# A change to a kernel

A Trainium2 kernel in raw Bass. Each change is traced through the code before it is run; then its result is given, and at the end why.

## The kernel

This version passes the check below. Parts that the changes do not touch are left out, as marked.

~~~python
from contextlib import ExitStack
import numpy as np
import concourse.bass as bass
from concourse import mybir
ALU = mybir.AluOpType
ACT = mybir.ActivationFunctionType
AX = mybir.AxisListType
F32 = mybir.dt.float32
F32R = mybir.dt.float32r
BF16 = mybir.dt.bfloat16
P = 128
WARM_UP, WARM_GAP = 14, 16
BANK = 512
def gated_cross_attention_moe(
    nc, x, ctx, pos, g_xattn, g_ffn, wq, wkv, wout, bout,
    sw1, sb1, sw2, sb2, rw1, rb1, rw2, rb2, router_w, router_b, out,
):
    B, N, D = x.shape
    C = ctx.shape[2]
    HD = 8
    H = D // HD
    NT = B * N // P
    TB = N // P
    KD = D // P
    GH = 4
    HR = P // GH
    NG = H // GH
    GROUPS = B * NG
    TOK = B * N
    HALF = TOK // 2
    SCALE = float(1.0 / np.sqrt(np.float32(HD)))
    EPS = 1e-5
    NS, _, HID = sw1.shape
    NE = rw1.shape[0]
    TOPK = 6
    RT = NE * HID // P
    assert RT * P == NE * HID and HALF == BANK and C == P
    SFULL, SREST = divmod(NS * HID, P)
    SHT = SFULL + 1
    TILES = SHT + RT
    SB_ROW = RT
    R_MAX = 3 * HD
    with ExitStack() as keep:
        def sb(name, shape, dt=F32, where=keep):
            return where.enter_context(nc.sbuf_tensor(name, shape, dt))
        def sem(name):
            return keep.enter_context(nc.semaphore(name))
# ... lines 48 to 50 left out
        ident = sb("ident", [P, P])
# ... lines 52 to 60 left out
        rtw_sb = sb("rtw_sb", [P, KD, NE])
        rtb_sb = sb("rtb_sb", [P, NE])
# ... lines 63 to 69 left out
        early = ExitStack()
        def sa(name, shape, dt=F32):
            return sb(name, shape, dt, early)
        wq_sb = sa("wq_sb", [P, KD, D])
# ... lines 74 to 78 left out
        trig = sa("trig", [P, 2, NT, 4])
        cos8 = sa("cos8", [P, NT, 4, 2])
        sin8 = sa("sin8", [P, NT, 4, 2])
        xn = sa("xn", [P, B, TB, D])
        xnT = sa("xnT", [P, B, TB, KD, P])
        ctxT = sa("ctxT", [P, NT, P])
        rot1 = sa("rot1", [P, TB, D])
        rot2 = sa("rot2", [P, TB, D])
        qk32 = sa("qk32", [P, 2, TB, D])
        Qx = sa("Qx", [P, NT, H, HR], F32R)
        Kx = sa("Kx", [P, NT, H, HR], F32R)
        Vx = sa("Vx", [P, NT, H, HR])
        QK = [sa(f"QK{i}", [P, 2, N], F32R) for i in range(4)]
        Kd = [sa(f"Kd{i}", [P, GH, N], F32R) for i in range(4)]
        QT = [sa(f"QT{i}", [P, N], F32R) for i in range(2)]
        nmax = [sa(f"nmax{i}", [P, TB, GH]) for i in range(2)]
        probs = [sa(f"probs{i}", [P, TB, GH, N]) for i in range(2)]
        oT = [sa(f"oT{i}", [P, N]) for i in range(2)]
        rden = [sa(f"rden{i}", [P, TB, GH]) for i in range(2)]
        early.close()
        w1h = [sb(f"w1h{i}", [P, KD, P], F32R) for i in range(3)]
        w1l = [sb(f"w1l{i}", [P, KD, P], F32R) for i in range(3)]
        w2h = [sb(f"w2h{i}", [P, D], F32R) for i in range(3)]
        w2l = [sb(f"w2l{i}", [P, D], F32R) for i in range(3)]
        hot = sb("hot", [3 * NE, NE], BF16)
        owner = sb("owner", [3 * NE, RT * P], BF16)
# ... lines 105 to 113 left out
        hl = [sb(f"hl{i}", [P, TOK], F32R) for i in range(2)]
        xT32 = sb("xT32", [P, KD, TOK])
        xTh = sb("xTh", [P, KD, TOK], F32R)
        xTl = sb("xTl", [P, KD, TOK], F32R)
        late_names = dict(lg=[P, NT, NE], pr=[P, NT, NE], gt=[P, NT, NE], eq=[P, NT, NE], sel=[P, NT, NE])
        lg, pr, gt, eq, sel = (sb(n, s) for n, s in late_names.items())
        PAD = NE // 2
        cum = [sb(f"cum{i}", [P, NT, PAD + NE]) for i in range(2)]
        top8 = sb("top8", [P, NT, 8])
        red = sb("red", [P, 4, NT])
        gates = sb("gates", [P, NT, NE + NS])
        gparts = sb("gparts", [P, NT, 3, NE], BF16)
        gTf = sb("gTf", [NE + NS, TOK])
# ... lines 127 to 129 left out
        psum = keep.enter_context(nc.psum_tensor("psum", [P, 8, BANK], F32))
        banks = [psum[:, i, :] for i in range(8)]
        x_ld = [sem(f"x_ld{b}") for b in range(B)]
        w_ld = [sem(f"w_ld{c}") for c in range(2)]
        pos_ld, ctx_ld, wq_ld, wkv_ld, gate_ld, out_w_ld, bias_ld, b2_ld = (
            sem(n) for n in ("pos_ld", "ctx_ld", "wq_ld", "wkv_ld", "gate_ld", "out_w_ld", "bias_ld", "b2_ld"))
        ws_ld = sem("ws_ld")
        warm = sem("warm")
        b1_clear, ident_ok, pads_ok, pool_step = sem("b1_clear"), sem("ident_ok"), sem("pads_ok"), sem("pool_step")
        kd_clear, v_pads_ok = sem("kd_clear"), sem("v_pads_ok")
        dve_step, act_step = sem("dve_step"), sem("act_step")
        veps_ok, root_ok = sem("veps_ok"), sem("root_ok")
        ang_ok, trig_ok, xn_ok, xT_mm, xT_ok, cT_mm, cT_ok = (
            sem(n) for n in ("ang_ok", "trig_ok", "xn_ok", "xT_mm", "xT_ok", "cT_mm", "cT_ok"))
        q_mm, kv_mm, rot_ok, qkv_read, hi_ok, lo_ok, v_ok = (
            sem(n) for n in ("q_mm", "kv_mm", "rot_ok", "qkv_read", "hi_ok", "lo_ok", "v_ok"))
        t_mm, t_ok, s_mm, s_max, mhi_ok, m_ok, t2_mm, q2_ok, st_mm, exp_ok, pv_mm, o_ok, ot_mm, rd_ok, norm_ok = (
            sem(n) for n in ("t_mm", "t_ok", "s_mm", "s_max", "mhi_ok", "m_ok", "t2_mm", "q2_ok",
                             "st_mm", "exp_ok", "pv_mm", "o_ok", "ot_mm", "rd_ok", "norm_ok"))
        kd_ld = [sem(f"kd_ld{i}") for i in range(4)]
        aT_mm, aT_ok, pj_mm, xn2_ok, x2T_mm, x2T_ok, rt_mm, lg_ok, xh_ok, xl_ok, pj_ok, xb_ok = (
            sem(n) for n in ("aT_mm", "aT_ok", "pj_mm", "xn2_ok", "x2T_mm", "x2T_ok", "rt_mm", "lg_ok", "xh_ok", "xl_ok", "pj_ok", "xb_ok"))
        b1_mm, b1_ok, sub_ok, pexp_ok, gates_ok, gparts_ok, gT_mm, gTf_ok, gT3_ok, owner_ok = (
            sem(n) for n in ("b1_mm", "b1_ok", "sub_ok", "pexp_ok", "gates_ok", "gparts_ok", "gT_mm", "gTf_ok", "gT3_ok", "owner_ok"))
        half_ok, ws_hi, ws_ok, h_mm, g_mm, relu_ok, hg_ok, hh_ok, hl_ok, y_mm, act_sync, pool_sync = (
            sem(n) for n in ("half_ok", "ws_hi", "ws_ok", "h_mm", "g_mm", "relu_ok", "hg_ok", "hh_ok", "hl_ok", "y_mm", "act_sync", "pool_sync"))
        y_done, yb_mm, res_ok, stored = (sem(n) for n in ("y_done", "yb_mm", "res_ok", "stored"))
        yT_ok = [sem(f"yT_ok{half}") for half in range(2)]
        A_CT, A_XT, A_Q, A_B1 = banks[0:2], banks[6:8], banks[0:2], banks[7]
        A_KV = [psum[:, 2:4, :], psum[:, 4:6, :]]
        S_BANK, ST_BANK, O_BANK, T_BANK, T2_BANK = banks[0:2], banks[2:5], banks[5], banks[6], banks[7]
        C_AT, C_PJ, C_XT, C_RT = banks[0:2], banks[2:6], banks[6:8] + banks[0:2], banks[2]
        Y_BANK = banks[0:4]
        H_BANK, G_BANK = banks[4:6], banks[6:8]
        E_BANK = banks[4:8]
        xf = x.rearrange("b (t p) d -> p (b t) d", p=P)
        of = out.rearrange("b (t p) d -> p (b t) d", p=P)
        def rows_to_partitions(v, n):
            return v.partition_broadcast(n)
        block = keep.enter_context(nc.Block())
        @block.sync
        def _(sp):
# ... lines 172 to 175 left out
            sp.dma_start(wout_sb[:, :, :], wout.rearrange("(k p) n -> p k n", p=P)).then_inc(out_w_ld, 16)
            sp.dma_start(rtw_sb[:, :, :], router_w.rearrange("(k p) n -> p k n", p=P)).then_inc(out_w_ld, 16)
            sp.dma_start(bout_sb[:, :], rows_to_partitions(bout, P)).then_inc(out_w_ld, 16)
            sp.dma_start(rtb_sb[:, :], rows_to_partitions(router_b, P)).then_inc(out_w_ld, 16)
            sp.dma_start(b2_sb[0:NE, :], rb2).then_inc(b2_ld, 16)
            sp.dma_start(b2_sb[NE:NE + NS, :], sb2).then_inc(b2_ld, 16)
# ... lines 182 to 200 left out
            for c in range(2):
# ... lines 202 to 204 left out
                t0, t1 = c * RT // 2, (c + 1) * RT // 2
                sp.dma_start(w2[:, t0:t1, :], w2v[:, t0:t1, :]).then_inc(w_ld[c], 16)
            for b in range(B):
                sp.wait_ge(res_ok, b + 1)
# ... lines 209 to 211 left out
        def _(pool):
            steps = [0]
            def then(ins):
                steps[0] += 1
                ins.then_inc(pool_step, 1)
                pool.wait_ge(pool_step, steps[0])
            pool.memset(b1rows[:, :], 0.0).then_inc(b1_clear, 1)
            then(pool.memset(ident[:, :], 0.0))
            then(pool.affine_select(out=ident[:, :], in_=ident[:, :], compare_op=ALU.not_equal, fill=1.0,
                                    base=0, pattern=[[-1, P]], channel_multiplier=1))
            pool.tensor_copy(ident_b[:, :], ident[:, :]).then_inc(ident_ok, 1)
            pool.memset(Qx[:, :, :, R_MAX:HR].bitcast(F32), 0.0).then_inc(pads_ok, 1)
            for i in range(4):
                last = pool.memset(Kd[i][:, :, :].bitcast(F32), 0.0)
            last.then_inc(kd_clear, 1)
            pool.memset(Vx[:, :, :, HD + 1:HR], 0.0).then_inc(v_pads_ok, 1)
            pool.memset(Vx[:, :, :, HD:HD + 1], 1.0).then_inc(v_pads_ok, 1)
            for b in range(B):
                pool.wait_ge(hi_ok, 2 * b + 1)
                rows = slice(TB * b, TB * b + TB)
                q32, k32 = (qk32[:, n].rearrange("p t (h d) -> p t h d", d=HD) for n in range(2))
                pool.tensor_tensor(Kx[:, rows, :, 2 * HD:3 * HD], k32, Kx[:, rows, :, 0:HD], ALU.subtract).then_inc(lo_ok, 1)
                pool.wait_ge(hi_ok, 2 * b + 2)
                pool.tensor_tensor(Qx[:, rows, :, HD:2 * HD], q32, Qx[:, rows, :, 0:HD], ALU.subtract).then_inc(lo_ok, 1)
            pool.wait_ge(act_step, 2)
            pool.wait_ge(out_w_ld, 64)
            then(pool.tensor_scalar(bout_sb[:, :], bout_sb[:, :], gx[:, 0:1], None, ALU.mult))
            pool.wait_ge(xn_ok, NT)
            pool.tensor_tensor(x_sb[:, :, :], x_sb[:, :, :], bout_sb[:, :].unsqueeze(1).to_broadcast([P, NT, D]),
                               ALU.add).then_inc(xb_ok, 1)
            pool.wait_ge(q_mm, B)
            pool.wait_ge(kv_mm, NT)
            pool.wait_ge(rot_ok, 2 * B)
            then(pool.memset(hot[:, :], 0.0))
            for part in range(3):
                then(pool.affine_select(out=hot[:, :], in_=hot[:, :], compare_op=ALU.not_equal, fill=1.0,
                                        base=-NE * part, pattern=[[-1, NE]], channel_multiplier=1))
            pool.tensor_copy(owner[:, :].rearrange("p (e h) -> p e h", h=HID),
                             hot[:, :].unsqueeze(2).to_broadcast([3 * NE, NE, HID])).then_inc(owner_ok, 1)
            pool.wait_ge(ws_ld, 16 * (KD + 2))
            for t in range(SHT):
# ... lines 253 to 261 left out
            def shared_low_part(u):
                t, half = u // 2, u % 2
                rows = P if t < SFULL else SREST
                cols = slice(half * HALF, (half + 1) * HALF)
                pool.wait_ge(hh_ok, u + 1)
                pool.tensor_tensor(hl[t % 2][0:rows, cols], hr[half][0:rows, :], hh[t % 2][0:rows, cols],
                                   ALU.subtract).then_inc(hl_ok, 1)
            pool.wait_ge(norm_ok, GROUPS)
            pool.memset(gates[:, :, NE:NE + NS], 1.0 / NS).then_inc(half_ok, 1)
            for b in range(B):
                cols = slice(TB * b * P, TB * (b + 1) * P)
                pool.wait_ge(xh_ok, b + 1)
                pool.tensor_tensor(xTl[:, :, cols], xT32[:, :, cols], xTh[:, :, cols], ALU.subtract).then_inc(xl_ok, 1)
            for u in range(2 * SHT):
                shared_low_part(u)
            for c in range(2):
                pool.wait_ge(w_ld[c], 16 * (KD + 1))
                with pool.Fori(c * RT // 4, (c + 1) * RT // 4) as it:
# ... lines 280 to 298 left out
        def _(act):
# ... lines 300 to 305 left out
            def square_root(n, tiles):
                act.wait_ge(veps_ok, n)
                act.activation(root[:, tiles], veps[:, tiles], ACT.Sqrt).then_inc(root_ok, 1)
            def evacuate(b):
                act.wait_ge(xT_mm, b + 1)
                act.activation(xnT[:, b], A_XT[b % 2].rearrange("p (t k q) -> p t k q", t=TB, k=KD), ACT.Copy).then_inc(xT_ok, 1)
            for c in range(2):
                act.wait_ge(cT_mm, c + 1)
                act.activation(ctxT[:, c * NT // 2:(c + 1) * NT // 2, :], A_CT[c].rearrange("p (t q) -> p t q", q=P),
                               ACT.Copy).then_inc(cT_ok, 1)
            square_root(1, slice(0, NT))
            def read_values(b):
                act.wait_ge(kv_mm, TB * (b + 1))
                for t in range(TB):
                    act.activation(Vx[:, TB * b + t, :, 0:HD], A_KV[b % 2][:, t, D:2 * D].rearrange("p (h d) -> p h d", d=HD),
                                   ACT.Copy).then_inc(v_ok, 1)
            def evacuate_t(i):
                act.wait_ge(t_mm, i + 1)
                if i >= 4:
                    act.wait_ge(s_mm, 4 * (i - 3))
                    act.wait_ge(kd_ld[i % 4], 64 * (i // 4))
                act.activation(QK[i % 4][:, :, :], T_BANK[:, :].rearrange("p (a n) -> p a n", a=2), ACT.Copy).then_inc(t_ok, 1)
            def high_parts(b):
                rows = slice(TB * b, TB * b + TB)
                q32, k32 = (qk32[:, n].rearrange("p t (h d) -> p t h d", d=HD) for n in range(2))
                act.wait_ge(rot_ok, 2 * b + 1)
                act.activation(Kx[:, rows, :, 0:HD], k32, ACT.Copy).then_inc(hi_ok, 1)
                act.activation(Kx[:, rows, :, HD:2 * HD], k32, ACT.Copy)
                act.wait_ge(rot_ok, 2 * b + 2)
                act.activation(Qx[:, rows, :, 0:HD], q32, ACT.Copy).then_inc(hi_ok, 1)
                act.activation(Qx[:, rows, :, 2 * HD:3 * HD], q32, ACT.Copy).then_inc(qkv_read, 1)
            read_values(0)
            read_values(1)
# ... lines 339 to 345 left out
            act.dma_start(w2s[0:SREST, SFULL, :], sflat2[SFULL * P:NS * HID, :]).then_inc(ws_ld, 16)
            for b in range(B):
                high_parts(b)
                if b + 2 < B:
                    read_values(b + 2)
                    evacuate(b + 2)
                if b == B - 2:
                    evacuate_t(0)
                    evacuate_t(1)
            act.wait_ge(gate_ld, 32)
            act.activation(gx[:, :], gx[:, :], ACT.Tanh).then_inc(act_step, 1)
            act.activation(gf[:, :], gf[:, :], ACT.Tanh).then_inc(act_step, 1)
            def exponentials(g, n):
                kt, hp = n // 2, n % 2
                if n == 0 and g >= 2:
                    act.wait_ge(pv_mm, 2 * (g - 1))
                act.wait_ge(st_mm, 4 * g + n + 1)
                act.activation(probs[g % 2][:, kt, 2 * hp:2 * hp + 2, :],
                               ST_BANK[(4 * g + n) % 3][:, :].rearrange("p (h q) -> p h q", h=2),
                               ACT.Exp, scale=SCALE).then_inc(exp_ok, 1)
            def step(i):
                g = i - 1
                if 0 <= g < GROUPS:
                    act.wait_ge(t2_mm, g + 1)
                    if g >= 2:
                        act.wait_ge(st_mm, 4 * (g - 1))
                    act.activation(QT[g % 2][:, :], T2_BANK[:, 0:N], ACT.Copy).then_inc(q2_ok, 1)
                if i + 2 < GROUPS:
                    evacuate_t(i + 2)
# ... lines 375 to 377 left out
                if 0 <= i - 2 < GROUPS:
                    act.wait_ge(pv_mm, 2 * (i - 1))
                    if i - 2 >= 2:
                        act.wait_ge(ot_mm, i - 3)
                    act.activation(oT[i % 2][:, :], O_BANK[:, 0:N], ACT.Copy).then_inc(o_ok, 1)
                if 0 <= g < GROUPS:
                    exponentials(g, 2)
# ... lines 385 to 388 left out
            for b in range(B):
                act.wait_ge(aT_mm, b + 1)
                act.activation(attnT[:, b], C_AT[b % 2].rearrange("p (t k q) -> p t k q", t=TB, k=KD),
                               ACT.Copy).then_inc(aT_ok, 1)
            square_root(2, slice(0, NT))
            def second_rows(b):
                act.wait_ge(x2T_mm, b + 1)
                cols = slice(TB * b * P, TB * (b + 1) * P)
                act.activation(xT32[:, :, cols].rearrange("p k (t q) -> p k t q", t=TB),
                               C_XT[b].rearrange("p (t k q) -> p k t q", t=TB, k=KD), ACT.Copy).then_inc(x2T_ok, 1)
            def second_rows_high(b):
                cols = slice(TB * b * P, TB * (b + 1) * P)
                act.wait_ge(x2T_ok, b + 1)
                act.activation(xTh[:, :, cols], xT32[:, :, cols], ACT.Copy).then_inc(xh_ok, 1)
            for b in range(B):
                second_rows(b)
            for b in range(B):
                second_rows_high(b)
            act.wait_ge(sub_ok, 1)
            act.activation(pr[:, :, :], lg[:, :, :], ACT.Exp).then_inc(pexp_ok, 1)
            act.wait_ge(b1_ok, 2)
            def relu_static(u):
                t, half = u // 2, u % 2
# ... lines 412 to 420 left out
                act.activation(hh[t % 2][0:rows, half * HALF:(half + 1) * HALF], hr[half][0:rows, :],
                               ACT.Copy).then_inc(hh_ok, 1)
            for u in range(2 * SHT):
                relu_static(u)
            for n, half in enumerate((1, 0)):
                act.wait_ge(gT_mm, n + 2)
                act.activation(gTf[:, half * HALF:(half + 1) * HALF], G_BANK[half][0:NE + NS, :],
                               ACT.Copy).then_inc(gTf_ok, 1)
            with act.Fori(0, RT // 2) as it:
                for j in range(2):
# ... lines 431 to 437 left out
            for half in range(2):
                act.wait_ge(y_done, half + 1)
                act.activation(yT[:, 0, half * HALF:(half + 1) * HALF], Y_BANK[half][:, :], ACT.Copy).then_inc(yT_ok[half], 1)
        @block.vector
        def _(dve):
            steps = [0]
            def then(ins):
                steps[0] += 1
                ins.then_inc(dve_step, 1)
                dve.wait_ge(dve_step, steps[0])
            TWO_PI = 2 * np.pi
            C1 = float(np.float32(6.28125))
            C2 = float(np.float32(TWO_PI - 6.28125))
            ROUND = float(1.5 * 2 ** 23)
            PI_BELOW = float(np.nextafter(np.float32(np.pi), np.float32(0)))
# ... lines 453 to 467 left out
            def statistics(first, n):
                for t in range(first, first + n):
                    ins = dve.bn_stats(stats[:, t, :], x_sb[:, t, :])
                return ins
            roots = [0]
            def inverse_deviation(first, n):
                rows = slice(first, first + n)
                for t in range(first, first + n):
                    ins = dve.bn_aggr(mv[:, t, :], stats[:, t, :])
                then(ins)
                dve.tensor_scalar(veps[:, rows], mv[:, rows, 1], EPS, None, ALU.add).then_inc(veps_ok, 1)
                roots[0] += 1
                dve.wait_ge(root_ok, roots[0])
                then(dve.reciprocal(rstd[:, rows], root[:, rows]))
                then(dve.tensor_tensor(newton[:, rows], rstd[:, rows], rstd[:, rows], ALU.mult))
                then(dve.tensor_tensor(newton[:, rows], newton[:, rows], veps[:, rows], ALU.mult))
                then(dve.tensor_scalar(newton[:, rows], newton[:, rows], -0.5, 1.5, ALU.mult, ALU.add))
                then(dve.tensor_tensor(rstd[:, rows], rstd[:, rows], newton[:, rows], ALU.mult))
            def normalise_rows(b, dst, done):
                for t in range(TB):
                    n = TB * b + t
                    dve.tensor_scalar(dst[:, t, :], x_sb[:, n, :], mv[:, n, 0:1], rstd[:, n:n + 1],
                                      ALU.subtract, ALU.mult).then_inc(done, 1)
            def rotate(b, n, psum):
                rows = slice(TB * b, TB * b + TB)
                c8, s8 = (v[:, rows].rearrange("p t f c -> p t (f c)").unsqueeze(2).to_broadcast([P, TB, H, 8])
                          for v in (cos8, sin8))
                src = psum.rearrange("p t (h d) -> p t h d", d=HD)
                t1, t2 = (v[:, :, :].rearrange("p t (h d) -> p t h d", d=HD) for v in (rot1, rot2))
                before = 2 * b + (1 - n)
                if before:
                    dve.wait_ge(rot_ok, before)
                dve.tensor_tensor(t1, src, c8, ALU.mult)
                then(dve.tensor_tensor(t2, src, s8, ALU.mult))
                pairs = [v.rearrange("p t (m c) -> p (t m) c", c=2) for v in (rot1[:, :, :], rot2[:, :, :], qk32[:, n])]
                if b:
                    dve.wait_ge(qkv_read, b)
                    dve.wait_ge(lo_ok, 2 * b)
                dve.tensor_tensor(pairs[2][:, :, 0], pairs[0][:, :, 0], pairs[1][:, :, 1], ALU.add)
                dve.tensor_tensor(pairs[2][:, :, 1], pairs[0][:, :, 1], pairs[1][:, :, 0], ALU.add).then_inc(rot_ok, 1)
            for b in range(B):
                dve.wait_ge(x_ld[b], 16)
# ... lines 510 to 514 left out
            dve.wait_ge(trig_ok, 1)
            dve.tensor_copy(cos8[:, :, :, :], trig[:, 1].unsqueeze(3).to_broadcast([P, NT, 4, 2]))
            dve.tensor_copy(sin8[:, :, :, 0], trig[:, 0])
            then(dve.tensor_scalar(sin8[:, :, :, 1], trig[:, 0], -1.0, None, ALU.mult))
            for b in range(B):
                dve.wait_ge(v_ok, TB * (b + 1))
                rotate(b, 1, A_KV[b % 2][:, :, 0:D])
                dve.wait_ge(q_mm, b + 1)
                rotate(b, 0, A_Q[b % 2].rearrange("p (t n) -> p t n", t=TB))
            dve.wait_ge(b1_mm, 1)
            dve.tensor_copy(b1cols[:, :], A_B1[:, 0:TILES]).then_inc(b1_ok, 1)
            dve.tensor_scalar(b1half[:, :], A_B1[:, SB_ROW:TILES], 1.0 / NS, None, ALU.mult).then_inc(b1_ok, 1)
            def row_max(i, n):
                qt, hp = n // 2, n % 2
                if n == 0 and i >= 2:
                    dve.wait_ge(m_ok, i - 1)
                dve.wait_ge(s_mm, 4 * i + n + 1)
                dve.tensor_reduce(nmax[i % 2][:, qt, 2 * hp:2 * hp + 2],
                                  S_BANK[n % 2][:, :].rearrange("p (h k) -> p h k", h=2),
                                  AX.X, ALU.max, negate=True).then_inc(s_max, 1)
            def normalise(i):
                b, g = i // NG, i % NG
                o = T2_BANK[:, 0:TB * P].rearrange("p (t h c) -> p t h c", t=TB, h=GH)
                if i >= 2:
                    dve.wait_ge(norm_ok, i - 1)
                dve.wait_ge(ot_mm, i + 1)
                dve.reciprocal(rden[i % 2][:, :, :], o[:, :, :, HD]).then_inc(rd_ok, 1)
                dve.wait_ge(rd_ok, i + 1)
                dst = attn[:, TB * b:TB * b + TB, GH * HD * g:GH * HD * (g + 1)].rearrange("p t (h d) -> p t h d", d=HD)
                dve.tensor_tensor(dst, o[:, :, :, 0:HD],
                                  rden[i % 2][:, :, :].unsqueeze(3).to_broadcast([P, TB, GH, HD]),
                                  ALU.mult).then_inc(norm_ok, 1)
            for i in range(GROUPS + 3):
                if i < GROUPS:
# ... lines 549 to 562 left out
            dve.wait_ge(act_step, 2)
            dve.wait_ge(xb_ok, 1)
            for s in range(B + 1):
                if s < B:
                    rows = slice(TB * s, TB * s + TB)
                    dve.wait_ge(pj_mm, s + 1)
                    dve.scalar_tensor_tensor(out=x_sb[:, rows, :], in0=C_PJ[s].rearrange("p (t n) -> p t n", t=TB),
                                             scalar=gx[:, 0:1], in1=x_sb[:, rows, :],
                                             op0=ALU.mult, op1=ALU.add).then_inc(pj_ok, 1)
                if s:
                    dve.wait_ge(pj_ok, s)
                    ins = statistics(TB * (s - 1), TB)
            then(ins)
            inverse_deviation(0, NT)
            for b in range(B):
                normalise_rows(b, xn2[:, b], xn2_ok)
            dve.wait_ge(rt_mm, 1)
            dve.tensor_tensor(lg[:, :, :], C_RT[:, 0:NT * NE].rearrange("p (t e) -> p t e", t=NT),
                              rtb_sb[:, :].unsqueeze(1).to_broadcast([P, NT, NE]), ALU.add).then_inc(lg_ok, 1)
            def per_expert(v):
                return v.unsqueeze(2).to_broadcast([P, NT, NE])
            dve.wait_ge(lg_ok, 1)
            then(dve.tensor_reduce(red[:, 0], lg[:, :, :], AX.X, ALU.max))
            dve.tensor_tensor(lg[:, :, :], lg[:, :, :], per_expert(red[:, 0]), ALU.subtract).then_inc(sub_ok, 1)
            for c in cum:
                dve.memset(c[:, :, 0:PAD], 0.0)
            dve.wait_ge(pexp_ok, 1)
            then(dve.tensor_reduce(red[:, 1], pr[:, :, :], AX.X, ALU.add))
# ... lines 591 to 621 left out
            with dve.Fori(0, RT // 2) as it:
                for j in range(2):
                    for half in range(2):
# ... lines 625 to 630 left out
                        dve.wait_ge(relu_ok, u + 1)
                        dve.tensor_tensor(hg[half][:, :], hr[half][:, :], G_BANK[half][:, :], ALU.mult).then_inc(hg_ok, 1)
                        dve.wait_ge(y_mm, it * 2 + (tt - 1))
                        dve.wait_ge(hg_ok, r + 1)
                        dve.tensor_copy(hh[tt % 2][:, cols], hg[half][:, :]).then_inc(hh_ok, 1)
                        dve.wait_ge(hh_ok, u + 1)
                        dve.tensor_tensor(hl[tt % 2][:, cols], hg[half][:, :], hh[tt % 2][:, cols],
                                          ALU.subtract).then_inc(hl_ok, 1)
            def second_half_rows(half):
                dve.wait_ge(y_done, half + 1)
                dve.tensor_copy(yT[:, 1, half * HALF:(half + 1) * HALF], Y_BANK[2 + half][:, :]).then_inc(yT_ok[half], 1)
            second_half_rows(0)
            second_half_rows(1)
            for b in range(B):
                rows = slice(TB * b, TB * b + TB)
                dve.wait_ge(yb_mm, b + 1)
                dve.scalar_tensor_tensor(out=res[:, rows, :], in0=E_BANK[b].rearrange("p (t n) -> p t n", t=TB),
                                         scalar=gf[:, 0:1], in1=x_sb[:, rows, :],
                                         op0=ALU.mult, op1=ALU.add).then_inc(res_ok, 1)
        @block.tensor
        def _(pe):
            pe.wait_ge(ident_ok, 1)
            def keep_warm(n, bank, count):
                for _ in range(n):
                    ins = pe.matmul(bank[:, 0:P], ident[:, :], ident[:, :], start=True, stop=True)
                ins.then_inc(warm, 1)
                pe.wait_ge(warm, count)
            keep_warm(WARM_UP, A_B1, 1)
            pe.wait_ge(ctx_ld, 16)
# ... lines 660 to 663 left out
            def transposed_rows(b):
                pe.wait_ge(xn_ok, TB * (b + 1))
                if b >= 2:
                    pe.wait_ge(xT_ok, b - 1)
                for t in range(TB):
                    for k in range(KD):
                        n = (t * KD + k) * P
                        ins = pe.transpose(A_XT[b % 2][:, n:n + P], xn[:, b, t, k * P:(k + 1) * P], ident[:, :])
                ins.then_inc(xT_mm, 1)
            def keys_values(b):
                pe.wait_ge(wkv_ld, 16)
                if b >= 2:
                    pe.wait_ge(rot_ok, 2 * (b - 2) + 1)
                    pe.wait_ge(v_ok, TB * (b - 1))
                for t in range(TB):
                    pe.matmul(A_KV[b % 2][:, t, :], ctxT[:, TB * b + t, :], wkv_sb[:, :], start=True, stop=True).then_inc(kv_mm, 1)
            def queries(b):
                pe.wait_ge(xT_ok, b + 1)
                pe.wait_ge(wq_ld, 16)
                if b >= 2:
                    pe.wait_ge(rot_ok, 2 * (b - 1))
                for t in range(TB):
                    for k in range(KD):
                        ins = pe.matmul(A_Q[b % 2][:, t * D:(t + 1) * D], xnT[:, b, t, k, :], wq_sb[:, k, :],
                                        start=(k == 0), stop=(k == KD - 1))
                ins.then_inc(q_mm, 1)
            pe.wait_ge(cT_ok, 2)
# ... lines 691 to 701 left out
            def transposes(i):
                b, g = i // NG, i % NG
                if g == 0:
                    pe.wait_ge(qkv_read, b + 1)
                    pe.wait_ge(lo_ok, 2 * (b + 1))
                if i:
                    pe.wait_ge(t_ok, i)
                for a, src in enumerate((Qx, Kx)):
                    for t in range(TB):
                        n = (a * TB + t) * P
                        ins = pe.transpose(T_BANK[:, n:n + P],
                                           src[:, TB * b + t, GH * g:GH * g + GH, :].rearrange("p h r -> p (h r)").bitcast(F32),
                                           ident[:, :])
                ins.then_inc(t_mm, 1)
            def scores(i, n):
                qt, hp = n // 2, n % 2
                if n == 0:
                    pe.wait_ge(kd_ld[i % 4], 64 * (i // 4 + 1))
                    pe.wait_ge(t_ok, i + 1)
                if 4 * i + n >= 2:
                    pe.wait_ge(s_max, 4 * i + n - 1)
                pe.matmul(S_BANK[n % 2], QK[i % 4][:, 0, qt * P:(qt + 1) * P], Kd[i % 4][:, 2 * hp:2 * hp + 2, :],
                          start=True, stop=True).then_inc(s_mm, 1)
            def transposes_with_max(i):
                b, g = i // NG, i % NG
                pe.wait_ge(m_ok, i + 1)
                if i >= 3:
                    pe.wait_ge(norm_ok, i - 2)
                for t in range(TB):
                    ins = pe.transpose(T2_BANK[:, t * P:(t + 1) * P],
                                       Qx[:, TB * b + t, GH * g:GH * g + GH, :].rearrange("p h r -> p (h r)").bitcast(F32),
                                       ident[:, :])
                ins.then_inc(t2_mm, 1)
            def shifted_scores(i, n):
                kt, hp = n // 2, n % 2
                if n == 0:
                    pe.wait_ge(q2_ok, i + 1)
                if 4 * i + n >= 3:
                    pe.wait_ge(exp_ok, 4 * i + n - 2)
                for h in range(2):
                    ins = pe.matmul(ST_BANK[(4 * i + n) % 3][:, h * N:(h + 1) * N],
                                    Kd[i % 4][:, 2 * hp + h, kt * P:(kt + 1) * P], QT[i % 2][:, :], start=True, stop=True)
                ins.then_inc(st_mm, 1)
            def values(i, kt):
                b, g = i // NG, i % NG
                pe.wait_ge(exp_ok, 4 * i + 2 * (kt + 1))
                if kt == 0 and i:
                    pe.wait_ge(o_ok, i)
                for h in range(GH):
                    ins = pe.matmul(O_BANK[HR * h:HR * h + HR, 0:N], Vx[:, TB * b + kt, GH * g + h, :],
                                    probs[i % 2][:, kt, h, :], start=(kt == 0), stop=(kt == TB - 1))
                ins.then_inc(pv_mm, 1)
            def outputs(i):
                pe.wait_ge(o_ok, i + 1)
                pe.wait_ge(q2_ok, min(i + 3, GROUPS))
                if i:
                    pe.wait_ge(norm_ok, i)
                for t in range(TB):
                    ins = pe.transpose(T2_BANK[:, t * P:(t + 1) * P], oT[i % 2][:, t * P:(t + 1) * P], ident[:, :])
                ins.then_inc(ot_mm, 1)
            pe.wait_ge(pads_ok, 2)
            pe.wait_ge(xT_ok, 3)
            transposes(0)
            queries(3)
            pe.wait_ge(bias_ld, 48)
            pe.wait_ge(xT_ok, 4)
            pe.transpose(A_B1[:, 0:TILES], b1rows[:, :], ident[0:TILES, 0:TILES]).then_inc(b1_mm, 1)
            transposes(1)
            pe.wait_ge(v_pads_ok, 2)
            pe.wait_ge(rot_ok, 2 * B)
            pe.wait_ge(v_ok, NT)
            pe.wait_ge(b1_ok, 2)
            for i in range(GROUPS + 3):
                new, shifted, weighted = i < GROUPS, 0 <= i - 1 < GROUPS, 0 <= i - 2 < GROUPS
                if new:
                    scores(i, 0)
# ... lines 778 to 800 left out
            def attention_transposed(b):
                if b >= 2:
                    pe.wait_ge(aT_ok, b - 1)
                for t in range(TB):
                    for k in range(KD):
                        n = (t * KD + k) * P
                        ins = pe.transpose(C_AT[b % 2][:, n:n + P], attn[:, TB * b + t, k * P:(k + 1) * P], ident[:, :])
                ins.then_inc(aT_mm, 1)
            def output_projection(b):
                pe.wait_ge(aT_ok, b + 1)
                for t in range(TB):
                    for k in range(KD):
                        ins = pe.matmul(C_PJ[b][:, t * D:(t + 1) * D], attnT[:, b, t, k, :], wout_sb[:, k, :],
                                        start=(k == 0), stop=(k == KD - 1))
                ins.then_inc(pj_mm, 1)
            def second_rows_transposed(b):
                pe.wait_ge(xn2_ok, TB * (b + 1))
                for t in range(TB):
                    for k in range(KD):
                        n = (t * KD + k) * P
                        ins = pe.transpose(C_XT[b][:, n:n + P], xn2[:, b, t, k * P:(k + 1) * P], ident[:, :])
                ins.then_inc(x2T_mm, 1)
            def router_scores(b):
                pe.wait_ge(x2T_ok, b + 1)
                for t in range(TB * b, TB * b + TB):
                    for k in range(KD):
                        ins = pe.matmul(C_RT[:, t * NE:(t + 1) * NE], xT32[:, k, t * P:(t + 1) * P], rtw_sb[:, k, :],
                                        start=(k == 0), stop=(k == KD - 1))
                return ins
            attention_transposed(0)
            attention_transposed(1)
            for b in range(B):
                output_projection(b)
                if b + 2 < B:
                    attention_transposed(b + 2)
            keep_warm(WARM_GAP, C_XT[0], 2)
            pe.wait_ge(pj_ok, B)
            for b in range(B):
                second_rows_transposed(b)
            for b in range(B):
                ins = router_scores(b)
            ins.then_inc(rt_mm, 1)
            def hidden(t, k2, rows, r=None):
                for half in range(2):
                    u = t * 2 + half
                    if not isinstance(t, int) or t:
                        pe.wait_ge(relu_ok, u - 1)
                        pe.wait_ge(hl_ok, u - 1)
                    pe.wait_ge(ws_ok, t * 2 + 1)
                    cols = slice(half * HALF, (half + 1) * HALF)
                    parts = [(w, v, k) for w, v in ((w1h, xTh), (w1l, xTh), (w1h, xTl)) for k in range(KD)]
                    for n, (w, v, k) in enumerate(parts):
                        if isinstance(t, int) and t == 0 and n in (0, 2 * KD):
                            pe.wait_ge(xl_ok if n else xh_ok, B // 2 * (half + 1))
                        ins = pe.matmul(H_BANK[half][0:rows, :], w[k2][:, k, 0:rows], v[:, k, cols],
                                        start=(n == 0), stop=(n == len(parts) - 1))
                    ins.then_inc(h_mm, 1)
                    if r is not None:
                        if isinstance(r, int) and r == 0 and half == 0:
                            pe.wait_ge(gTf_ok, 2)
                        pe.matmul(G_BANK[half], owner[:, bass.ds(r * P, P)], gT3[:, cols],
                                  start=True, stop=True).then_inc(g_mm, 1)
            def result(t, k2, rows, halves=(0, 1), first=False, last=False):
                pe.wait_ge(ws_ok, t * 2 + 2)
                for half in halves:
                    pe.wait_ge(hl_ok, t * 2 + half + 1)
                    cols = slice(half * HALF, (half + 1) * HALF)
                    for k in range(KD):
                        wc = slice(k * P, (k + 1) * P)
                        for n, (w, v) in enumerate(((w2h, hh), (w2l, hh), (w2h, hl))):
                            ins = pe.matmul(Y_BANK[2 * k + half], w[k2][0:rows, wc], v[t % 2 if isinstance(t, int) else k2][0:rows, cols],
                                            start=(first and n == 0), stop=(last and n == 2), skip_group_check=True)
                return ins
            hidden(0, 0, P)
            pe.wait_ge(lg_ok, 1)
            for t in range(SHT - 1):
                hidden(t + 1, t + 1, P if t + 1 < SFULL else SREST)
                result(t, t, P, first=(t == 0)).then_inc(y_mm, 1)
            def gates_transposed(half):
                for c in range(NT // 2):
                    ins = pe.transpose(G_BANK[half][0:NE + NS, c * P:(c + 1) * P], gates[:, half * (NT // 2) + c, :], ident[:, :])
                ins.then_inc(gT_mm, 1)
# ... lines 883 to 915 left out
_INS = ['x', 'ctx_1024', 'fside_BxSx2_0', 'g_xattn', 'g_ffn', 'L0_xattn_Wq', 'L0_xattn_Wkv', 'L0_xattn_Wout',
        'L0_xattn_bout', 'L0_ffn_sw1', 'L0_ffn_sb1', 'L0_ffn_sw2', 'L0_ffn_sb2', 'L0_ffn_rw1', 'L0_ffn_rb1',
        'L0_ffn_rw2', 'L0_ffn_rb2', 'L0_ffn_router_w', 'L0_ffn_router_b']
_OUTS = [((4, 256, 256), 'float32')]
def kernel(**inputs):
# ... lines 921 to 926 left out
    for name in _INS:
        a = _np.ascontiguousarray(inputs[name])
        arrays[f"in_{name}_dram"] = a
        args.append(nc.dram_tensor(f"in_{name}_dram", a.shape, _mybir.dt.from_np(a.dtype), kind="ExternalInput").ap())
    for i, (shape, dtype) in enumerate(_OUTS):
        dt = _mybir.dt.from_np(_np.dtype(dtype))
        args.append(nc.dram_tensor(f"out_{i}_dram", shape, dt, kind="ExternalOutput").ap())
# ... lines 934 to 938 left out
~~~

## The check

Each version is built for the chip and then run in the instruction-level simulator with its race detector on. The run must end, and the outputs must be finite and agree with the reference within bounds. A version can fail by a data race, a semaphore race, a deadlock, NaN or inf, wrong values, a read of memory that it has not written, or a refusal by the build. The simulator fills memory that was never written with NaN and refuses most reads of bytes that still belong to an earlier tile.

## Change 1, to the kernel above

~~~diff
--- before.py
+++ after.py
@@ -9,7 +9,7 @@
 F32R = mybir.dt.float32r
 BF16 = mybir.dt.bfloat16
 P = 128
-WARM_UP, WARM_GAP = 14, 16
+WARM_UP, WARM_START, WARM_GAP = 14, 16, 23
 BANK = 512
 def gated_cross_attention_moe(
     nc, x, ctx, pos, g_xattn, g_ffn, wq, wkv, wout, bout,
@@ -82,8 +82,6 @@
         xn = sa("xn", [P, B, TB, D])
         xnT = sa("xnT", [P, B, TB, KD, P])
         ctxT = sa("ctxT", [P, NT, P])
-        rot1 = sa("rot1", [P, TB, D])
-        rot2 = sa("rot2", [P, TB, D])
         qk32 = sa("qk32", [P, 2, TB, D])
         Qx = sa("Qx", [P, NT, H, HR], F32R)
         Kx = sa("Kx", [P, NT, H, HR], F32R)
@@ -95,6 +93,8 @@
         probs = [sa(f"probs{i}", [P, TB, GH, N]) for i in range(2)]
         oT = [sa(f"oT{i}", [P, N]) for i in range(2)]
         rden = [sa(f"rden{i}", [P, TB, GH]) for i in range(2)]
+        turned = [v[:, :, :, :].rearrange("p t h n -> p (t h n)").rearrange("p (n s t c) -> p n s t c", n=2, s=2, t=TB)
+                  for v in probs]
         early.close()
         w1h = [sb(f"w1h{i}", [P, KD, P], F32R) for i in range(3)]
         w1l = [sb(f"w1l{i}", [P, KD, P], F32R) for i in range(3)]
@@ -117,6 +117,7 @@
         xTl = sb("xTl", [P, KD, TOK], F32R)
         late_names = dict(lg=[P, NT, NE], pr=[P, NT, NE], gt=[P, NT, NE], eq=[P, NT, NE], sel=[P, NT, NE])
         lg, pr, gt, eq, sel = (sb(n, s) for n, s in late_names.items())
+        lgT = sb("lgT", [P, N])
         PAD = NE // 2
         cum = [sb(f"cum{i}", [P, NT, PAD + NE]) for i in range(2)]
         top8 = sb("top8", [P, NT, 8])
@@ -134,7 +135,8 @@
         pos_ld, ctx_ld, wq_ld, wkv_ld, gate_ld, out_w_ld, bias_ld, b2_ld = (
             sem(n) for n in ("pos_ld", "ctx_ld", "wq_ld", "wkv_ld", "gate_ld", "out_w_ld", "bias_ld", "b2_ld"))
         ws_ld = sem("ws_ld")
-        warm = sem("warm")
+        warm, turn_mul = sem("warm"), sem("turn_mul")
+        lgT_mm, lgT_ok = sem("lgT_mm"), sem("lgT_ok")
         b1_clear, ident_ok, pads_ok, pool_step = sem("b1_clear"), sem("ident_ok"), sem("pads_ok"), sem("pool_step")
         kd_clear, v_pads_ok = sem("kd_clear"), sem("v_pads_ok")
         dve_step, act_step = sem("dve_step"), sem("act_step")
@@ -147,18 +149,19 @@
             sem(n) for n in ("t_mm", "t_ok", "s_mm", "s_max", "mhi_ok", "m_ok", "t2_mm", "q2_ok",
                              "st_mm", "exp_ok", "pv_mm", "o_ok", "ot_mm", "rd_ok", "norm_ok"))
         kd_ld = [sem(f"kd_ld{i}") for i in range(4)]
-        aT_mm, aT_ok, pj_mm, xn2_ok, x2T_mm, x2T_ok, rt_mm, lg_ok, xh_ok, xl_ok, pj_ok, xb_ok = (
-            sem(n) for n in ("aT_mm", "aT_ok", "pj_mm", "xn2_ok", "x2T_mm", "x2T_ok", "rt_mm", "lg_ok", "xh_ok", "xl_ok", "pj_ok", "xb_ok"))
+        aT_mm, aT_ok, pj_mm, xn2_ok, x2T_mm, x2T_ok, rt_mm, lg_ok, xl_ok, pj_ok, xb_ok = (
+            sem(n) for n in ("aT_mm", "aT_ok", "pj_mm", "xn2_ok", "x2T_mm", "x2T_ok", "rt_mm", "lg_ok", "xl_ok", "pj_ok", "xb_ok"))
         b1_mm, b1_ok, sub_ok, pexp_ok, gates_ok, gparts_ok, gT_mm, gTf_ok, gT3_ok, owner_ok = (
             sem(n) for n in ("b1_mm", "b1_ok", "sub_ok", "pexp_ok", "gates_ok", "gparts_ok", "gT_mm", "gTf_ok", "gT3_ok", "owner_ok"))
         half_ok, ws_hi, ws_ok, h_mm, g_mm, relu_ok, hg_ok, hh_ok, hl_ok, y_mm, act_sync, pool_sync = (
             sem(n) for n in ("half_ok", "ws_hi", "ws_ok", "h_mm", "g_mm", "relu_ok", "hg_ok", "hh_ok", "hl_ok", "y_mm", "act_sync", "pool_sync"))
         y_done, yb_mm, res_ok, stored = (sem(n) for n in ("y_done", "yb_mm", "res_ok", "stored"))
+        xh_ok = [sem(f"xh_ok{half}") for half in range(2)]
         yT_ok = [sem(f"yT_ok{half}") for half in range(2)]
         A_CT, A_XT, A_Q, A_B1 = banks[0:2], banks[6:8], banks[0:2], banks[7]
         A_KV = [psum[:, 2:4, :], psum[:, 4:6, :]]
         S_BANK, ST_BANK, O_BANK, T_BANK, T2_BANK = banks[0:2], banks[2:5], banks[5], banks[6], banks[7]
-        C_AT, C_PJ, C_XT, C_RT = banks[0:2], banks[2:6], banks[6:8] + banks[0:2], banks[2]
+        C_AT, C_PJ, C_XT, C_RTT, C_RT = banks[0:2], banks[2:6], banks[6:8] + banks[0:2], banks[2], banks[3]
         Y_BANK = banks[0:4]
         H_BANK, G_BANK = banks[4:6], banks[6:8]
         E_BANK = banks[4:8]
@@ -270,7 +273,7 @@
             pool.memset(gates[:, :, NE:NE + NS], 1.0 / NS).then_inc(half_ok, 1)
             for b in range(B):
                 cols = slice(TB * b * P, TB * (b + 1) * P)
-                pool.wait_ge(xh_ok, b + 1)
+                pool.wait_ge(xh_ok[b // (B // 2)], b % (B // 2) + 1)
                 pool.tensor_tensor(xTl[:, :, cols], xT32[:, :, cols], xTh[:, :, cols], ALU.subtract).then_inc(xl_ok, 1)
             for u in range(2 * SHT):
                 shared_low_part(u)
@@ -349,8 +352,9 @@
                 if b + 2 < B:
                     read_values(b + 2)
                     evacuate(b + 2)
+                if b == B - 3:
+                    evacuate_t(0)
                 if b == B - 2:
-                    evacuate_t(0)
                     evacuate_t(1)
             act.wait_ge(gate_ld, 32)
             act.activation(gx[:, :], gx[:, :], ACT.Tanh).then_inc(act_step, 1)
@@ -399,10 +403,12 @@
             def second_rows_high(b):
                 cols = slice(TB * b * P, TB * (b + 1) * P)
                 act.wait_ge(x2T_ok, b + 1)
-                act.activation(xTh[:, :, cols], xT32[:, :, cols], ACT.Copy).then_inc(xh_ok, 1)
+                act.activation(xTh[:, :, cols], xT32[:, :, cols], ACT.Copy).then_inc(xh_ok[1], 1)
             for b in range(B):
                 second_rows(b)
-            for b in range(B):
+            act.wait_ge(lgT_mm, B)
+            act.activation(lgT[:, :], C_RTT[:, 0:N], ACT.Copy).then_inc(lgT_ok, 1)
+            for b in range(B // 2, B):
                 second_rows_high(b)
             act.wait_ge(sub_ok, 1)
             act.activation(pr[:, :, :], lg[:, :, :], ACT.Exp).then_inc(pexp_ok, 1)
@@ -488,18 +494,21 @@
                     n = TB * b + t
                     dve.tensor_scalar(dst[:, t, :], x_sb[:, n, :], mv[:, n, 0:1], rstd[:, n:n + 1],
                                       ALU.subtract, ALU.mult).then_inc(done, 1)
-            def rotate(b, n, psum):
+            def multiply_turns(b, n, psum):
                 rows = slice(TB * b, TB * b + TB)
                 c8, s8 = (v[:, rows].rearrange("p t f c -> p t (f c)").unsqueeze(2).to_broadcast([P, TB, H, 8])
                           for v in (cos8, sin8))
                 src = psum.rearrange("p t (h d) -> p t h d", d=HD)
-                t1, t2 = (v[:, :, :].rearrange("p t (h d) -> p t h d", d=HD) for v in (rot1, rot2))
-                before = 2 * b + (1 - n)
-                if before:
-                    dve.wait_ge(rot_ok, before)
-                dve.tensor_tensor(t1, src, c8, ALU.mult)
-                then(dve.tensor_tensor(t2, src, s8, ALU.mult))
-                pairs = [v.rearrange("p t (m c) -> p (t m) c", c=2) for v in (rot1[:, :, :], rot2[:, :, :], qk32[:, n])]
+                if b >= 2:
+                    dve.wait_ge(rot_ok, 2 * (b - 1))
+                for part, factor in enumerate((c8, s8)):
+                    ins = dve.tensor_tensor(turned[b % 2][:, n, part].rearrange("p t (h d) -> p t h d", d=HD),
+                                            src, factor, ALU.mult)
+                ins.then_inc(turn_mul, 1)
+            def add_turns(b, n):
+                pairs = [v.rearrange("p t (m c) -> p (t m) c", c=2)
+                         for v in (turned[b % 2][:, n, 0], turned[b % 2][:, n, 1], qk32[:, n])]
+                dve.wait_ge(turn_mul, 2 * b + 2 - n)
                 if b:
                     dve.wait_ge(qkv_read, b)
                     dve.wait_ge(lo_ok, 2 * b)
@@ -518,9 +527,11 @@
             then(dve.tensor_scalar(sin8[:, :, :, 1], trig[:, 0], -1.0, None, ALU.mult))
             for b in range(B):
                 dve.wait_ge(v_ok, TB * (b + 1))
-                rotate(b, 1, A_KV[b % 2][:, :, 0:D])
+                multiply_turns(b, 1, A_KV[b % 2][:, :, 0:D])
                 dve.wait_ge(q_mm, b + 1)
-                rotate(b, 0, A_Q[b % 2].rearrange("p (t n) -> p t n", t=TB))
+                multiply_turns(b, 0, A_Q[b % 2].rearrange("p (t n) -> p t n", t=TB))
+                add_turns(b, 1)
+                add_turns(b, 0)
             dve.wait_ge(b1_mm, 1)
             dve.tensor_copy(b1cols[:, :], A_B1[:, 0:TILES]).then_inc(b1_ok, 1)
             dve.tensor_scalar(b1half[:, :], A_B1[:, SB_ROW:TILES], 1.0 / NS, None, ALU.mult).then_inc(b1_ok, 1)
@@ -576,12 +587,18 @@
             inverse_deviation(0, NT)
             for b in range(B):
                 normalise_rows(b, xn2[:, b], xn2_ok)
+            for b in range(B // 2):
+                dve.wait_ge(x2T_ok, b + 1)
+                cols = slice(TB * b * P, TB * (b + 1) * P)
+                dve.tensor_copy(xTh[:, :, cols], xT32[:, :, cols]).then_inc(xh_ok[0], 1)
             dve.wait_ge(rt_mm, 1)
-            dve.tensor_tensor(lg[:, :, :], C_RT[:, 0:NT * NE].rearrange("p (t e) -> p t e", t=NT),
-                              rtb_sb[:, :].unsqueeze(1).to_broadcast([P, NT, NE]), ALU.add).then_inc(lg_ok, 1)
+            for t in range(TB):
+                dve.tensor_tensor(lg[:, :, :].rearrange("p (b t) e -> p b t e", t=TB)[:, :, t],
+                                  C_RT[:, t * P:(t + 1) * P].rearrange("p (b e) -> p b e", b=B),
+                                  rtb_sb[:, :].unsqueeze(1).to_broadcast([P, B, NE]), ALU.add).then_inc(lg_ok, 1)
             def per_expert(v):
                 return v.unsqueeze(2).to_broadcast([P, NT, NE])
-            dve.wait_ge(lg_ok, 1)
+            dve.wait_ge(lg_ok, TB)
             then(dve.tensor_reduce(red[:, 0], lg[:, :, :], AX.X, ALU.max))
             dve.tensor_tensor(lg[:, :, :], lg[:, :, :], per_expert(red[:, 0]), ALU.subtract).then_inc(sub_ok, 1)
             for c in cum:
@@ -673,7 +690,7 @@
             def keys_values(b):
                 pe.wait_ge(wkv_ld, 16)
                 if b >= 2:
-                    pe.wait_ge(rot_ok, 2 * (b - 2) + 1)
+                    pe.wait_ge(turn_mul, 2 * (b - 2) + 1)
                     pe.wait_ge(v_ok, TB * (b - 1))
                 for t in range(TB):
                     pe.matmul(A_KV[b % 2][:, t, :], ctxT[:, TB * b + t, :], wkv_sb[:, :], start=True, stop=True).then_inc(kv_mm, 1)
@@ -681,7 +698,7 @@
                 pe.wait_ge(xT_ok, b + 1)
                 pe.wait_ge(wq_ld, 16)
                 if b >= 2:
-                    pe.wait_ge(rot_ok, 2 * (b - 1))
+                    pe.wait_ge(turn_mul, 2 * (b - 1))
                 for t in range(TB):
                     for k in range(KD):
                         ins = pe.matmul(A_Q[b % 2][:, t * D:(t + 1) * D], xnT[:, b, t, k, :], wq_sb[:, k, :],
@@ -767,8 +784,11 @@
             pe.wait_ge(xT_ok, 4)
             pe.transpose(A_B1[:, 0:TILES], b1rows[:, :], ident[0:TILES, 0:TILES]).then_inc(b1_mm, 1)
             transposes(1)
+            pe.wait_ge(turn_mul, 2 * (B - 1))
+            pe.wait_ge(v_ok, TB * (B - 1))
+            keep_warm(WARM_START, A_KV[0][:, 0], 2)
             pe.wait_ge(v_pads_ok, 2)
-            pe.wait_ge(rot_ok, 2 * B)
+            pe.wait_ge(turn_mul, 2 * B)
             pe.wait_ge(v_ok, NT)
             pe.wait_ge(b1_ok, 2)
             for i in range(GROUPS + 3):
@@ -822,23 +842,25 @@
                 ins.then_inc(x2T_mm, 1)
             def router_scores(b):
                 pe.wait_ge(x2T_ok, b + 1)
-                for t in range(TB * b, TB * b + TB):
-                    for k in range(KD):
-                        ins = pe.matmul(C_RT[:, t * NE:(t + 1) * NE], xT32[:, k, t * P:(t + 1) * P], rtw_sb[:, k, :],
-                                        start=(k == 0), stop=(k == KD - 1))
-                return ins
+                for k in range(KD):
+                    ins = pe.matmul(C_RTT[NE * b:NE * b + NE, 0:N], rtw_sb[:, k, :],
+                                    xT32[:, k, N * b:N * b + N], start=(k == 0), stop=(k == KD - 1))
+                ins.then_inc(lgT_mm, 1)
             attention_transposed(0)
             attention_transposed(1)
             for b in range(B):
                 output_projection(b)
                 if b + 2 < B:
                     attention_transposed(b + 2)
-            keep_warm(WARM_GAP, C_XT[0], 2)
+            keep_warm(WARM_GAP, C_XT[0], 3)
             pe.wait_ge(pj_ok, B)
             for b in range(B):
                 second_rows_transposed(b)
             for b in range(B):
-                ins = router_scores(b)
+                router_scores(b)
+            pe.wait_ge(lgT_ok, 1)
+            for t in range(TB):
+                ins = pe.transpose(C_RT[:, t * P:(t + 1) * P], lgT[:, t * P:(t + 1) * P], ident[:, :])
             ins.then_inc(rt_mm, 1)
             def hidden(t, k2, rows, r=None):
                 for half in range(2):
@@ -851,7 +873,10 @@
                     parts = [(w, v, k) for w, v in ((w1h, xTh), (w1l, xTh), (w1h, xTl)) for k in range(KD)]
                     for n, (w, v, k) in enumerate(parts):
                         if isinstance(t, int) and t == 0 and n in (0, 2 * KD):
-                            pe.wait_ge(xl_ok if n else xh_ok, B // 2 * (half + 1))
+                            if n:
+                                pe.wait_ge(xl_ok, B // 2 * (half + 1))
+                            else:
+                                pe.wait_ge(xh_ok[half], B // 2)
                         ins = pe.matmul(H_BANK[half][0:rows, :], w[k2][:, k, 0:rows], v[:, k, cols],
                                         start=(n == 0), stop=(n == len(parts) - 1))
                     ins.then_inc(h_mm, 1)
@@ -872,7 +897,7 @@
                                             start=(first and n == 0), stop=(last and n == 2), skip_group_check=True)
                 return ins
             hidden(0, 0, P)
-            pe.wait_ge(lg_ok, 1)
+            pe.wait_ge(lg_ok, TB)
             for t in range(SHT - 1):
                 hidden(t + 1, t + 1, P if t + 1 < SFULL else SREST)
                 result(t, t, P, first=(t == 0)).then_inc(y_mm, 1)
~~~

### Trace

1. The hunks, in diff order.
- Constants: `WARM_START` is new at 16, and `WARM_GAP` goes from 16 to 23.
- `rot1` and `rot2` go. `turned` views `probs[0..1]`. `lgT` [P, N] is new.
- Semaphores `turn_mul`, `lgT_mm` and `lgT_ok` are new, and `xh_ok` becomes two.
- `C_RTT` is bank 2 and `C_RT` moves to bank 3.
- Pool waits on `xh_ok[b // 2]`.
- ACT runs `evacuate_t(0)` one trip earlier, copies `lgT`, and makes `xTh` only for b=2,3.
- DVE: `rotate` splits into multiply and add, `xTh` is made for b=0,1, and `lg` comes in TB pieces.
- PE: `turn_mul` replaces `rot_ok` in `keys_values`, `queries` and before attention. A warm-up lands on `A_KV[0][:, 0]`. Router scores are transposed, and the waits in `hidden` and on `lg_ok` change.

2. Shapes. The output is (4,256,256), so B=4, N=256, D=256, TB=2, NT=8, KD=2, H=32, NG=8 and GROUPS=32. `"p (b e) -> p b e"` over 128 columns needs NE=32, and `hot` with 3*NE partitions caps NE at 42. `probs[i]` has 2·4·256=2048 elements per partition. The view n=2, s=2, t=2 leaves c=256, which equals D. Both are F32, so the view fits.

3. Does `turned` overwrite or lose data between trips? `multiply_turns(b)` for b=2 waits `rot_ok` 2, after both adds of b=0. For b=3 it waits 4, after b=1. `add_turns(b,1)` waits `turn_mul` 2b+1 and `add_turns(b,0)` waits 2b+2: values 1,2 at b=0, 5,6 at b=2, 7,8 at b=3. The increment sits on the second product, and the first precedes it on a queue the Trainium skill (PSUM page) describes as strict FIFO. Every read-after-write has its wait.

4. Can softmax overwrite `turned` while an add still reads it? `exponentials(0,0)` writes `probs[0]` after `st_mm` 1. PE reaches any attention matmul only past `pe.wait_ge(b1_ok, 2)`. Those increments come from DVE instructions issued after `add_turns(3,0)`, so they complete after all adds. The weaker `turn_mul` 8 wait does not matter here. The `b1_ok` line closes it for both halves.

5. PSUM reuse with `turn_mul`. `keys_values(2)` waits 1 (K product of b=0) and `keys_values(3)` waits 3. `queries(2)` waits 2 and `queries(3)` waits 4, which are the Q products of b=0 and b=1. `v_ok` still covers ACT's reads. Before attention, `turn_mul` 8 releases banks 0-1 and 4-5.

6. Does the reordering make a cycle? `rot_ok` 1 now needs `q_mm` 1, hence `xT_ok` 1. The only printed evacuations in the loop are b+2, so those of 0 and 1 must be in the left-out lines before it; the printed lines cannot show their exact place. `high_parts(1)` needs `rot_ok` 3, so `q_mm` 2 and `xT_ok` 2, also before the loop. `queries(2)` needs `xT_ok` 3, which ACT gives after `high_parts(0)` without needing b=1. Nothing in the printed chain points back.

7. `evacuate_t(0)` at b=1 waits `t_mm` 1. `transposes(0)` needs `xT_ok` 3, `qkv_read` 1 and `lo_ok` 2, all from earlier trips. `queries(3)` follows and needs `xT_ok` 4, which comes from `evacuate(3)`, placed just before `evacuate_t(0)`. `evacuate_t(1)` waits `t_mm` 2, after `t_ok` 1, which is now available sooner. ACT reads bank 6 while PE uses bank 1 and then bank 7. No cycle and no shared bank.

8. Warm-up on bank 2. Last readers are DVE for K of b=2 (`turn_mul` 5) and ACT for V of b=2 (`v_ok` 6). The waits are `turn_mul` 6 and `v_ok` 6. `A_KV[0][:, 0]` is [P, 512], so `bank[:, 0:P]` is legal. `warm` counts 1, 2, 3. Bank 2 is next written by attention with `start=True`.

9. Removed buffers: do later tensors now cover something live? `rot1` and `rot2` took 4096 B, so `qk32` onward moves down. `hot` and `owner` are written after `q_mm`, `kv_mm` and `rot_ok` 8, but without waiting for ACT's last read of `qk32`. Is `qk32` reached? The weight parts take 12·1024=12288 B and `hot` 64 B. With three weight slots, NS*HID is below 384; for NS=2, RT is below 48 and `owner` at most 12288 B, ending by 24640. `qk32` begins no earlier than 2048+2048+768+8192+8192+4096=25344, taking `wkv_sb` as [P, 2D]. The regions stay apart on that reading. The waits for `w1`/`w2` loads are left out and cannot be judged. `lgT` adds 1024 B while the early group shrinks 4096 B; the total cannot be formed.

10. Router product. Output is `C_RTT[32b:32b+32, 0:256]`, K=128, M=32, moving width 256, starting at partitions 0, 32, 64, 96. The Trainium skill's PSUM page says `first_mm` clears the bank only on the quadrants written, so group b leaves others alone. The four groups fill all 128 partitions, so `lgT` has no unwritten row. Bank 2 was `C_PJ[0]`, freed by `pj_ok` B.

11. Does the layout match? `lgT[32b+e, n]` transposed in piece t gives partition p, column 32b+e, for token t·128+p of b. `lg` viewed as `(b t) e` at `[:, :, t]` is row 2b+t. These agree, and the bias broadcasts over b. `lgT_ok` guards the PE read and `rt_mm` the DVE read of bank 3. Two increments match `lg_ok` TB in DVE and PE, and imply that banks 2 and 3 were read before `result` writes `Y_BANK`.

12. Split of `xTh`. DVE increments `xh_ok[0]` for b=0,1 and ACT `xh_ok[1]` for b=2,3. Pool waits (0,1), (0,2), (1,1), (1,2). `hidden(0)` waits `xh_ok[half]` 2 and `xl_ok` 2 or 4. Were one semaphore kept, either engine could meet a count; the split prevents that. DVE waits `x2T_ok` after issuing all `xn2`, and ACT's `lgT_mm` 4 needs only `x2T_ok`, so this tail ends. An F32R copy on DVE is the same form as `hh`.

13. Weighing. No fault follows from the printed lines. The riskiest new access is `turned` sharing bytes with `probs`, closed by `pe.wait_ge(b1_ok, 2)`. What remains is shifted addresses against unseen load waits, and any unseen use of the old counts. The forecast is that the version passes.

Verdict before the run: it passes the check (chance of passing: 84 in 100).

### Result

The version passed the check.

## Why change 1 passed

A near version failed with a data race:

~~~text
PsumBankConflict: PSUM bank conflict (core 0): DVE READ(psum) and the earlier PE WRITE(psum) both use PSUM bank 7, partitions 0-31, and nothing orders them: the earlier instruction is PE instruction #85 and engine DVE is only synchronized with PE instructions through #67.
Prior Instruction I-2343 :  PE Matmult out=[dt.float32@psum_set+3584:[[4096, 128], [1, 128]]] in=[dt.float32@ident_set:[[128, 128], [1, 128]], dt.float32@ident_set:[[128, 128], [1, 128]]] start_tensor_calc=True stop_tensor_calc=True tile_size=(128, 128) tile_position=(0, 0) 
[cut]
~~~

From that version to this one:

~~~diff
--- before.py
+++ after.py
@@ -96,5 +96,4 @@
         turned = [v[:, :, :, :].rearrange("p t h n -> p (t h n)").rearrange("p (n s t c) -> p n s t c", n=2, s=2, t=TB)
                   for v in probs]
-        lgT = sa("lgT", [P, N])
         early.close()
         w1h = [sb(f"w1h{i}", [P, KD, P], F32R) for i in range(3)]
@@ -119,4 +118,5 @@
         late_names = dict(lg=[P, NT, NE], pr=[P, NT, NE], gt=[P, NT, NE], eq=[P, NT, NE], sel=[P, NT, NE])
         lg, pr, gt, eq, sel = (sb(n, s) for n, s in late_names.items())
+        lgT = sb("lgT", [P, N])
         PAD = NE // 2
         cum = [sb(f"cum{i}", [P, NT, PAD + NE]) for i in range(2)]
@@ -691,5 +691,5 @@
                 pe.wait_ge(wkv_ld, 16)
                 if b >= 2:
-                    pe.wait_ge(rot_ok, 2 * (b - 2) + 1)
+                    pe.wait_ge(turn_mul, 2 * (b - 2) + 1)
                     pe.wait_ge(v_ok, TB * (b - 1))
                 for t in range(TB):
@@ -699,5 +699,5 @@
                 pe.wait_ge(wq_ld, 16)
                 if b >= 2:
-                    pe.wait_ge(rot_ok, 2 * (b - 1))
+                    pe.wait_ge(turn_mul, 2 * (b - 1))
                 for t in range(TB):
                     for k in range(KD):
@@ -785,7 +785,9 @@
             pe.transpose(A_B1[:, 0:TILES], b1rows[:, :], ident[0:TILES, 0:TILES]).then_inc(b1_mm, 1)
             transposes(1)
-            keep_warm(WARM_START, T2_BANK, 2)
+            pe.wait_ge(turn_mul, 2 * (B - 1))
+            pe.wait_ge(v_ok, TB * (B - 1))
+            keep_warm(WARM_START, A_KV[0][:, 0], 2)
             pe.wait_ge(v_pads_ok, 2)
-            pe.wait_ge(rot_ok, 2 * B)
+            pe.wait_ge(turn_mul, 2 * B)
             pe.wait_ge(v_ok, NT)
             pe.wait_ge(b1_ok, 2)
~~~

The most fragile place is the added `keep_warm(WARM_START, A_KV[0][:, 0], 2)`: 16 PE writes into PSUM whose earlier contents other engines read. The near version warmed `T2_BANK`, which is bank 7 and also `A_B1`. DVE reads that bank in `dve.tensor_copy(b1cols[:, :], A_B1[:, 0:TILES])` and the `b1half` line after `b1_mm` 1, and PE took no wait for those reads before warming; `pe.wait_ge(b1_ok, 2)` came only afterwards. The message gives the PE output at element 3584 = 7·512, bank 7, against a DVE read with DVE synchronized only through #67. The DVE instruction is likely one of those two copies, since the printed part of the message does not name it.

Here the target is bank 2. Its last readers are DVE's K product of b=2 (`turn_mul` 5) and ACT's V copy of b=2, t=0 (`v_ok` 5). The added `pe.wait_ge(turn_mul, 2 * (B - 1))` and `pe.wait_ge(v_ok, TB * (B - 1))` both wait for 6. The deciding rule, that two engines on one bank and quadrant must be ordered, stands in the message and on the Trainium skill's PSUM page.

The softmax reuse of `turned` is held by `pe.wait_ge(b1_ok, 2)`; no version without it was run.

On a chip. No chip run of this version is shown, and a pass in the simulator leaves that open.

The trace in hindsight. Step 8 decided it: it found bank 2, both classes of reader and both waits. One detail there is false: "ACT for V of b=2 (v_ok 6)". The bank 2 read is t=0, counted at 5; 6 belongs to t=1 in bank 3, and the wait covers both. Step 13 ranks `turned` over `probs` as riskiest, while the near version broke at the warm-up bank. Step 9 is also wrong that `hot` and `owner` are written "without waiting for ACT's last read of `qk32`": Pool first passes `pool.wait_ge(act_step, 2)`, and the printed increments of `act_step` sit on the two Tanh activations that ACT issues after all of `high_parts`. Steps 6 and 9 rested partly on left-out lines, step 9 also on an assumed NS=2 and `wkv_sb` shape, and step 12 on the unprinted type of `hh`. The pass settles, for the check, the doubts about the left-out waits, the moved addresses and the DVE copy into `xTh`.

To carry over. When filler matmuls are added to keep PE warm, find every engine that last reads the target bank, under any of its names, and check that PE waits for those reads before the filler rather than after it.
